# A change to a kernel

A Trainium2 kernel in Tile. Each change is traced through the code before it is run; then its result is given, and at the end why.

## The inputs

From the reference program:

~~~python
kernel_name = 'mk_gnn_resnorm_d1_gnn_r8_23a17b'
~~~

The reference program's inputs, by name, type and shape:

~~~text
x: float32 [12500, 160]
src: int32 [400000]
dst: int32 [400000]
edge_attr_4: float32 [400000, 4]
edge_attr_64: float32 [400000, 64]
node_vec1: float32 [12500, 1]
L0_gnn_lin1_ws: float32 [64, 64]
L0_gnn_lin1_wv: float32 [32, 32]
L0_gnn_fc_w1: float32 [64, 64]
L0_gnn_fc_w2: float32 [64, 224]
L0_gnn_sc_ws: float32 [64, 96]
L0_gnn_sc_wv: float32 [32, 32]
L0_gnn_lin2_ws: float32 [96, 96]
L0_gnn_lin2_wv: float32 [128, 32]
~~~

## The kernel

This version passes the check below. Parts that the changes do not touch are left out, as marked.

~~~python
import math
from contextlib import ExitStack
import concourse.bass as bass
import concourse.tile as tile
from concourse import mybir
from concourse.bass import ds
from concourse.masks import make_identity
from concourse._compat import with_exitstack
F32 = mybir.dt.float32
I32 = mybir.dt.int32
I16 = mybir.dt.int16
U8 = mybir.dt.uint8
# ... lines 13 to 17 left out
PSUM = bass.MemoryType.PSUM
P = 128
S = 64
V = 32
V3 = 3 * V
D = S + V3
# ... lines 24 to 28 left out
W = 16
Q = 4
# ... lines 31 to 33 left out
NF = 4
# ... lines 35 to 37 left out
NO = 16
NWT = 224
NPR = 2 * S + 3 * V3
ROWS = 4 * W
ROW = 4 * D
OFF_SP = (74, 67, 65, 32)
OFF_ACT = (86, 72, 70, 4)
OFF_COUNT = (0, 0)
OFF_LAST = 776
OFF_MARGIN = 2
RAWS = 25
RAW_FIRST = 30
RAW_EVERY = 30
RAW_STEPS = [RAW_FIRST + RAW_EVERY * r for r in range(RAWS)]
# ... lines 52 to 61 stand in the diff
    tc: tile.TileContext,
    x,
    xs_t,
    xv_t,
    attr,
    src,
    dst,
    dst_b,
    ea,
    es_t,
    lin1_ws,
    lin1_wv,
    fc_w1,
    fc_w2,
# ... lines 76 to 80 left out
):
    nc = tc.nc
    N = x.shape[0]
# ... lines 84 to 90 left out
    assert NP >= N - 1 + W
    consts = ctx.enter_context(tc.tile_pool(name="consts", bufs=1))
    dram = ctx.enter_context(tc.tile_pool(name="dram", bufs=1, space=bass.MemoryType.DRAM))
    h_tab = dram.tile([N, D], F32, name="h_tab")
    NG = -(-NB // NO)
# ... lines 96 to 101 left out
    rel = consts.tile([P, TT], I16, name="rel")
    rows = consts.tile([NG, NO], I32, name="rows")
    early = consts.tile([1, 1], F32, name="early")
    zero = consts.tile([P, 1], F32, name="zero")
    nc.vector.memset(zero, 0.0)
    again = consts.tile([1, 1], I32, name="again")
    redo = consts.tile([1, 1], I32, name="redo")
    loads = ctx.enter_context(tc.tile_pool(name="loads", bufs=2))
    deep = ctx.enter_context(tc.tile_pool(name="deep", bufs=4))
    ends = ctx.enter_context(ExitStack())
    ends_pool = ends.enter_context(tc.tile_pool(name="ends", bufs=1))
# ... lines 113 to 115 left out
    def quads(halves):
        out = []
        for t in range(0, max(halves), 2):
            out.append([(half, u) for half in range(2) for u in range(t, t + 2) if u < halves[half]])
# ... lines 120 to 124 left out
    if left < TT:
        assert BT <= TT - left < 2 * BT
        chunks.append((left, (BT, TT - left - BT)))
    def tile_of(c, half, u):
        if c < WIDE:
            return chunks[c][0] + half * SIDE + u
        return chunks[c][0] + u // BT * 2 * BT + half * BT + u % BT
# ... lines 132 to 137 left out
    for b in range(NB):
        j, half = place_of(b)
        assert half == len(pair_blocks.setdefault(j, []))
        pair_blocks[j].append(b)
    steps = []
    for c, (_, halves) in enumerate(chunks):
        for i, slots in enumerate(quads(halves)):
            steps.append((c, i, [(tile_of(c, half, u), half, u) for half, u in slots]))
    c, _, first_four = steps[-2]
    final = first_four + steps[-1][2]
    assert len(final) == 2 * BT - 1 and len(steps[-3][2]) == Q
# ... lines 149 to 155 left out
    steps.insert(EARLY, steps.pop(-2))
    aheads = {}
    def ahead(t):
        a0 = t // AHEAD * AHEAD
        if a0 not in aheads:
            n = min(AHEAD, TT - a0)
            idx = loads.tile([P, AHEAD], I32, name="idx")
            eat = loads.tile([P, AHEAD, 4], F32, name="eat", bufs=1)
            k = 0
            while k < n:
                g, u = divmod(a0 + k, GT)
# ... lines 167 to 176 left out
    def strided(a, k, dims):
        a = a[:, k:k + 1]
        return bass.AP(tensor=a.tensor, offset=a.offset,
# ... lines 180 to 187 left out
    def by_wide_slots(out, of, n, f):
        m = n // CT
        assert m * CT == n
        for half in range(2):
            for k in range(2):
                f(strided(out, 2 * half + k, [(CT, m), (Q, SIDE // 2)]),
                  strided(of, half * SIDE + k, [(CT, m), (2, SIDE // 2)]))
    ess = {}
    def load_chunk(c, queue=nc.sync):
# ... lines 197 to 199 left out
        es = ess[c] = loads.tile([2 * S, SIDE * P], F32, name="es")
        for half, n in enumerate(halves):
            to = es[half * S:(half + 1) * S]
            if c < WIDE:
                e0 = (t0 + half * SIDE) * P
                queue.dma_start(to, es_t[:, e0:e0 + SIDE * P])
                continue
            e0 = (t0 + half * BT) * P
            if n < BT:
                queue.dma_start(to[:, :n * P], es_t[:, e0:e0 + n * P])
# ... lines 210 to 212 left out
            queue.dma_start(
                to[:, :n * P].rearrange("c (q e) -> c q e", e=EB),
                bass.AP(tensor=full.tensor, offset=full.offset,
                        ap=[full.ap[0], [2 * EB, k], [1, EB]]))
    ident = consts.tile([P, P], F32, name="ident")
    make_identity(nc, ident)
    iota_i = ends_pool.tile([P, P], I32, name="iota_i")
    nc.gpsimd.iota(iota_i, pattern=[[1, P]], base=0, channel_multiplier=0)
    eps = consts.tile([P, 1], F32, name="eps")
    nc.vector.memset(eps, 1e-5)
    assert all(T % 6 == 0 for T in RAW_STEPS)
    raw_of = {T: r for r, T in enumerate(RAW_STEPS)}
    NC = SIDE + 2
    raw_cols = ends_pool.tile([P, RAWS, NC], I32, name="raw_cols")
    hi_of = consts.tile([P, RAWS * Q], F32, name="hi_of")
    lo_rows = consts.tile([RAWS * Q, P], F32, name="lo_rows")
    row_of = consts.tile([P, 1], F32, name="row_of")
    iota_p = consts.tile([P, P], F32, name="iota_p")
    l1v = consts.tile([V3, V3], F32, name="l1v")
    nc.vector.memset(l1v, 0.0)
    def load_raw_columns(a, b, k=0, n=NC):
        for r in range(a, b):
            t = steps[RAW_STEPS[r]][2][0][0]
            assert [u for u, _, _ in steps[RAW_STEPS[r]][2]] == [t + k for k in RAW_TILES]
        g, u = divmod(RAW_TILE0 + a * Q * RAW_EVERY + k, GT)
        assert u - (GT - Q * RAW_EVERY) * (b - a - 1) >= 0 and u + n <= GT
        of = src[g][:, u:u + n]
        nc.sync.dma_start(raw_cols[:, a:b, k:k + n],
                          bass.AP(tensor=of.tensor, offset=of.offset,
                                  ap=[of.ap[0], [P * GT - (GT - Q * RAW_EVERY), b - a], [1, n]]))
# ... lines 243 to 249 stand in the diff
    bases_row = ends_pool.tile([1, NB], I32, name="bases_row")
    whole = NB // NO
    def first_edges(b, shape):
        of = dst[0:1, BT * b:]
        return bass.AP(tensor=of.tensor, offset=of.offset,
                       ap=[[BT * NO, shape[0]], [BT, shape[1]]])
    def load_bases():
        with nc.allow_non_contiguous_dma(reason="one word per block"):
            nc.sync.dma_start(bases_row, first_edges(0, (1, NB)))
            nc.sync.dma_start(rows[:whole], first_edges(0, (whole, NO)))
            if whole < NG:
                nc.sync.dma_start(rows[whole:, :NB - whole * NO],
                                  first_edges(whole * NO, (1, NB - whole * NO)))
    U = 4
    assert U == NF and P == NF * V
    FOURS = N // (NF * P)
    ath4 = consts.tile([P, FOURS * NF], F32, name="ath4")
# ... lines 267 to 270 left out
    with tc.tile_pool(name="nodes", bufs=3) as nodes, tc.tile_pool(
        name="nodes_ps", bufs=6, space=PSUM
    ) as nps, tc.tile_pool(name="z_ps", bufs=2, space=PSUM) as zps:
        loaded = []
        def times(n, w):
            return bass.AP(tensor=w.tensor, offset=w.offset, ap=[[0, n], *w.ap])
        def load(c0):
            cn = min(CH, N - c0)
            quarters = 4 if cn == CH else 1
            assert quarters == 4 or cn <= U * P
            xa = nodes.tile([P, CH], F32, name="xa")
            nc.sync.dma_start(xa[:S, :cn], xs_t[:, c0:c0 + cn])
            nc.sync.dma_start(xa[S:, :cn], xv_t[:2 * V, c0:c0 + cn])
            xz = nodes.tile([P, U * P], F32, name="xz")
            cq = cn // quarters
            z = xv_t[2 * V:, c0:c0 + cq]
            nc.sync.dma_start(xz[:quarters * V, :cq],
                              bass.AP(tensor=z.tensor, offset=z.offset,
                                      ap=[[cq, quarters], [z.ap[0][0], V], [1, cq]]))
            loaded.append((c0, cn, quarters, cq, xa, xz))
        def load_maps():
            raw = ends_pool.tile([2 * S, NWT], F32, name="raw")
            for half in range(2):
                r = slice(half * S, (half + 1) * S)
# ... lines 295 to 297 left out
        def bases():
            base_f = ends_pool.tile([1, NB], F32, name="base_f")
            nc.vector.tensor_copy(base_f, bases_row)
            for b0 in range(0, NB, U * P):
                b1 = min(NB, b0 + U * P)
                ps = nps.tile([P, U, P], F32, name="hp").rearrange("p u c -> p (u c)")
                nc.tensor.matmul(ps[:, :b1 - b0], ones, base_f[:, b0:b1], start=True, stop=True)
                nc.scalar.copy(lo[:, b0:b1], ps[:, :b1 - b0])
# ... lines 306 to 313 left out
        at = consts.tile([P, NT], F32, name="at")
        nc.scalar.dma_start(at, attr)
        l1 = consts.tile([P, P], F32, name="l1")
# ... lines 317 to 328 left out
        ath = consts.tile([P, NT], F32, name="ath")
# ... lines 330 to 333 left out
        nc.vector.tensor_copy(spread[:, :, P - V:P], ident.rearrange("p (b k) -> p k b", k=NF))
# ... lines 335 to 342 left out
        load(starts[0])
        load_raw_columns(4, RAWS)
        for c0 in starts[1:3]:
            load(c0)
        kept_rows = []
        for r in range(RAWS):
            rg = kept.tile([P, Q, D], F32, name="raw_rows")
            for t, k in enumerate(RAW_TILES):
                nc.gpsimd.indirect_dma_start(
                    out=rg[:, t, :], out_offset=None, in_=x,
                    in_offset=bass.IndirectOffsetOnAxis(ap=raw_cols[:, r, k:k + 1], axis=0))
            kept_rows.append((r, rg))
        def store_raw(n):
            for _ in range(n):
                r, rg = kept_rows.pop(0)
# ... lines 358 to 364 left out
        scales.append((l1v, l1v, 1.0 / math.sqrt(V)))
        scs = consts.tile([S, V3], F32, name="scs")
        nc.sync.dma_start(scs, sc_ws)
        scales.append((scs, scs, 1.0 / math.sqrt(S)))
        scv = consts.tile([V3, V3], F32, name="scv")
        nc.vector.memset(scv, 0.0)
        wv3 = ends_pool.tile([V3, V], F32, name="wv3")
        nc.sync.dma_start(wv3, times(3, sc_wv))
        for i in range(3):
            r = slice(i * V, (i + 1) * V)
            scales.append((scv[r, r], wv3[r], 1.0 / math.sqrt(V)))
# ... lines 376 to 378 left out
            of_l2[name] = ends_pool.tile([P, n, w.shape[1]], F32, name=name)
            for a in range(4):
                nc.sync.dma_start(of_l2[name][a * V:(a + 1) * V],
                                  w.rearrange("(b r) c -> r b c", r=V))
        al_s = 0.25 / math.sqrt(96)
        al_v = 0.25 / math.sqrt(128)
        maps = [("s", 0, ("w1a", "w1b"), lin2_ws, 0, 0, al_s)]
        maps += [("v", 0, (f"B{i}",), lin2_wv, S, i * V, al_v) for i in range(3)]
        for i, j, l in CYC:
            maps += [("s", 1 + i, (f"C{i}",), lin2_ws, S, 0, al_s / math.sqrt(3)),
                     ("v", 1 + i, ("w2a", "w2b"), lin2_wv, 0, i * V, al_v),
                     ("v", 1 + i, (f"D{j}",), lin2_wv, S + V, l * V, -al_v / math.sqrt(2)),
                     ("v", 1 + i, (f"D{l}",), lin2_wv, S + V, j * V, al_v / math.sqrt(2))]
# ... lines 392 to 404 stand in the diff
            ps = nps.tile([P, U, P], F32, name="hp").rearrange("p u c -> p (u c)")
            nc.tensor.transpose(ps[:RAWS * Q, :P], lo_of, ident)
            nc.scalar.copy(lo_rows, ps[:RAWS * Q, :P])
        def scale():
            nc.vector.tensor_copy(iota_p, iota_i)
            part = ends_pool.tile([P, RAWS * Q], I32, name="part")
            parts = part.rearrange("p (r a b) -> p r a b", a=2, b=2)
            of = bass.AP(tensor=raw_cols.tensor, offset=raw_cols.offset,
                         ap=[raw_cols.ap[0], [NC, RAWS], [SIDE, 2], [1, 2]])
            nc.vector.tensor_scalar(parts, of, P.bit_length() - 1, None,
                                    op0=OP.logical_shift_right)
            nc.vector.tensor_copy(hi_of, part)
            nc.vector.tensor_scalar(parts, of, P - 1, None, op0=OP.bitwise_and)
            nc.vector.tensor_copy(lo_of, part)
            diagonal = ends_pool.tile([P, P], F32, name="diagonal")
            nc.vector.tensor_mul(diagonal, ident, iota_p)
# ... lines 421 to 426 left out
            for m, of, by in scales:
                nc.vector.tensor_scalar_mul(m, of, by)
        for block, c0 in enumerate(starts):
# ... lines 430 to 436 left out
            first = c0 // P
            full = cn // P
            fours = cn == CH
            assert not fours or c0 + cn <= FOURS * NF * P
            by = at4 if fours else at
            for t0 in range(0, nt, U):
# ... lines 443 to 449 left out
                nc.vector.tensor_mul(
                    ht[:, t0:t0 + k, :P], ps[:, :k],
                    by[:, first + t0:first + t0 + k, None].to_broadcast([P, k, P]))
                if t0 + k < nt <= t0 + U:
                    n = cn - full * P
                    nc.vector.tensor_scalar(ht[:n, full, :P], ps[:n, full - t0],
                                            at[:n, first + full:first + full + 1], None, op0=OP.mult)
# ... lines 457 to 464 left out
            if quarters == 4:
                nc.vector.tensor_mul(
                    ht[:, :, P:].rearrange("p (q u) c -> p u q c", q=4), pz,
                    by[:, first:first + 4 * U].rearrange("p (q u) -> p u q", q=4)[:, :, :, None]
                    .to_broadcast([P, U, 4, V]))
            else:
                nc.vector.tensor_mul(ht[:, :full, P:], pz[:, :full, 0],
                                     at[:, first:first + full, None].to_broadcast([P, full, V]))
            if cn > full * P:
                n = cn - full * P
                nc.vector.tensor_scalar(ht[:n, full, P:], pz[:n, full, 0],
                                        at[:n, first + full:first + full + 1], None, op0=OP.mult)
# ... lines 477 to 485 left out
            if block + 3 < len(starts):
                load(starts[block + 3])
# ... lines 488 to 495 left out
    def relative(out, of, b0, m):
        l = lo[:, b0:b0 + 1]
        nc.vector.tensor_tensor(
            out, of, bass.AP(tensor=l.tensor, offset=l.offset,
# ... lines 500 to 508 left out
    for t in range(T0 + by_slots(rel[:, T0:], dt[:, T0:], TT - T0,
                                 lambda o, i, b0, m: relative(o, i, T0 // BT + b0, m)), TT):
# ... lines 511 to 515 left out
    acc = sums.tile([V3, 2, NP], F32, name="acc")
    ZP = 16
    assert NP % ZP == 0
    def clear(k):
        c = slice(k * (NP // ZP), (k + 1) * (NP // ZP))
        nc.scalar.copy(acc[:, :, c], zero[:V3, :, None].to_broadcast([V3, 2, NP // ZP]))
    def hidden(pool, psum, es, halves, t0, n):
        ph = psum.tile([2 * S, Q * P], F32, name="ph", tag="misc")
        hid = pool.tile([2 * S, Q * P], F32, name="hid", bufs=3)
        ends = [max(0, min(n, m - t0)) for m in halves]
        assert ends[0] >= ends[1]
# ... lines 527 to 533 left out
    def gather(pool, idx):
        hg = pool.tile([P, Q, D], F32, name="hg")
        for t, i in enumerate(idx):
            nc.gpsimd.indirect_dma_start(
                out=hg[:, t, :], out_offset=None, in_=h_tab,
                in_offset=bass.IndirectOffsetOnAxis(ap=i, axis=0))
        return hg
    def weights(both, b, hid, slots):
        pw = both[b]
        n = len(slots)
        for t in sorted(range(n), key=lambda t: (slots[t][1], slots[t][0])):
            half, c = slots[t]
            r = slice(half * S, (half + 1) * S)
# ... lines 547 to 549 left out
    def products(pool, pw, hg, n, between=None):
        pr = pool.tile([P, Q, NPR], F32, name="pr", bufs=3)
        full = pr[:, :n, PIECE["w2a"] * V:]
        two = bass.AP(tensor=full.tensor, offset=full.offset,
                      ap=[full.ap[0], full.ap[1], [(PIECE["w1a"] - PIECE["w2a"]) * V, 2], [1, S]])
        nc.vector.tensor_mul(
            two,
            pw[:, :n, :2 * S].rearrange("p t (k c) -> p t k c", k=2),
            hg[:, :n, None, :S].to_broadcast([P, n, 2, S]))
        if between:
            between.pop(0)()
        for k, first in enumerate(("D0", "C0", "B0")):
            first = PIECE[first] * V
            nc.vector.tensor_mul(
                pr[:, :n, first:first + V3].rearrange("p t (i c) -> p t i c", i=3),
                pw[:, :n, None, 2 * S + k * V:2 * S + (k + 1) * V].to_broadcast([P, n, 3, V]),
                hg[:, :n, S:].rearrange("p t (i c) -> p t i c", i=3))
            if between:
                between.pop(0)()
        return pr
    def select(pool, r, e):
        oh = pool.tile([P, W], F32, name="oh")
        nc.vector.tensor_tensor(oh, r.to_broadcast([P, W]), iota, op=OP.is_equal)
        sel = pool.tile([P, 1, 4, W], F32, name="sel1")
        nc.vector.tensor_mul(sel, oh[:, None, None, :].to_broadcast([P, 1, 4, W]),
                             e[:, None, :, None].to_broadcast([P, 1, 4, W]))
        return sel
    sorted_eat = {}
    def by_slot(t):
        a0, _, eat = ahead(t)
        if a0 not in sorted_eat:
            n = min(AHEAD, TT - a0)
            eas = loads.tile([P, AHEAD, 4], F32, name="eas")
            if a0 + n <= WIDE * CT:
                by_wide_slots(eas, eat, n, nc.scalar.copy)
                m = n
            else:
                assert a0 >= WIDE * CT
                m = by_slots(eas, eat, n, lambda o, i, b0, m: nc.scalar.copy(o, i))
            for k in range(m, n):
                o = slot_of[a0 + k] - a0
                nc.scalar.copy(eas[:, o], eat[:, k])
            sorted_eat[a0] = eas
        return sorted_eat[a0]
    def one_hot(pw, tiles):
        n = len(tiles)
        t0 = slot_of[tiles[0][0]]
        oh = pw[:, :n, NWT:NWT + W]
        nc.vector.tensor_tensor(oh, rel[:, t0:t0 + n, None].to_broadcast([P, n, W]),
                                pw[:, 0:1, NWT + W:].to_broadcast([P, n, W]), op=OP.is_equal)
        return oh
    def select_quad(pool, oh, tiles, by=None):
        n = len(tiles)
        u = slot_of[tiles[0][0]] % AHEAD
        e = by_slot(tiles[0][0])[:, u:u + n]
        if by is not None:
            scaled = pool.tile([P, Q, 4], F32, name="scaled", bufs=1)
            nc.vector.tensor_mul(scaled, e, by[:, :, None].to_broadcast([P, Q, 4]))
            e = scaled
        sel = pool.tile([P, Q, 4, W], F32, name="sel", bufs=3)
        nc.vector.tensor_mul(
            sel[:, :n], oh[:, :, None, :].to_broadcast([P, n, 4, W]),
            e[:, :, :, None].to_broadcast([P, n, 4, W]))
        return sel
# ... lines 614 to 638 stand in the diff
        return pool.tile([V3, 2, NO, W], F32, name="os", bufs=1)
    def add(base, os, b):
        window = acc[:, :, ds(base, W)]
        nc.vector.tensor_add(window, window, os[:, :, b])
    def finish(fin, psum, t0, nt, p, most=NF):
        whole = nt if p == P else nt - 1
        fours = nt == NF and p == P and t0 % NF == 0 and t0 + nt <= FOURS * NF
        def nodes_in(a, nodes_of, n):
            if fours:
                return a[nodes_of, :].rearrange("(p t) d -> p t d", t=NF)
            return a[nodes_of, :].rearrange("(t p) d -> p t d", p=n)
        parts = [(slice(t0 * P, (t0 + whole) * P), slice(0, whole), P)] if whole else []
        if whole < nt:
            parts.append((slice((t0 + whole) * P, (t0 + whole) * P + p), slice(whole, nt), p))
        xts, held = [], []
        def load():
            xt = fin.tile([P, most, D], F32, name="xt", bufs=2)
            xts.append(xt)
            if whole < nt:
                nc.vector.memset(xt[:, whole], 0.0)
            for nodes_of, k, n in parts:
                nc.sync.dma_start(xt[:n, k], nodes_in(x, nodes_of, n))
        def turn(k):
            if not held:
                for name, shape in (("sg", [V3]), ("y", [D]), ("st", [6]), ("mv", [2]),
                                    ("rs", []), ("nm", [])):
                    held.append(fin.tile([P, NF, *shape], F32, name=name)[:, :most])
            sg, y = held[:2]
            c = (t0 + k) * P
            half = (ath4 if fours else ath)[:, t0 + k:t0 + k + 1]
            pp = psum.tile([P, 2, V3], F32, name="pp", tag="misc")
            for m in range(2):
                of = (acc[:, m, t0 * P:(t0 + NF) * P].rearrange("c (p k) -> c k p", k=NF)[:, k]
                      if fours else acc[:, m, c:c + P])
                nc.tensor.transpose(pp[:, m], of, ident[:V3, :V3])
            nc.scalar.activation(sg[:, k], pp[:, 0], AF.Tanh, scale=half)
            def rest():
                gated(pp, sg[:, k], half, xts[0][:, k], y[:, k])
# ... lines 677 to 700 left out
        return load, [lambda k=k: turn(k) for k in range(nt)] + [
            moments, root, scales, lambda: norm(0, 2), lambda: norm(2, 4), lambda: None, store]
    def gated(pp, sg, half, xt, y):
# ... lines 704 to 709 left out
        nc.vector.scalar_tensor_tensor(y[:, :S], pp[:, 0, :S], half, xt[:, :S],
                                       op0=OP.mult, op1=OP.add)
        nc.vector.scalar_tensor_tensor(
            y[:, S:].rearrange("p (c i) -> p c i", i=3),
            pp[:, 1].rearrange("p (i c) -> p c i", i=3), half,
            xt[:, S:].rearrange("p (c i) -> p c i", i=3), op0=OP.mult, op1=OP.add)
    def finish_last(fin, psum, y_pool, y_tag, t0, nt, p):
# ... lines 717 to 724 left out
        sg = fin.tile([P, NF, V3], F32, name="sg")
# ... lines 726 to 729 left out
        def turn(k):
            c = (t0 + k) * P
            pp = turned_of[k] = psum.tile([P, 2, V3], F32, name="pp", tag="misc")
            for m in range(2):
                nc.tensor.transpose(pp[:, m], acc[:, m, c:c + P], ident[:V3, :V3])
            nc.scalar.activation(sg[:, k], pp[:, 0], AF.Tanh, scale=ath[:, t0 + k:t0 + k + 1])
        def rest(k):
            half = ath[:, t0 + k:t0 + k + 1]
            pp = turned_of.pop(k)
# ... lines 739 to 744 left out
            nc.vector.scalar_tensor_tensor(y[:, k], y[:, k], half, xt[:, k], op0=OP.mult, op1=OP.add)
# ... lines 746 to 759 left out
    def finish_again(fin, late, psum, t, p):
        window = late.tile([V3, 2, NO, W], F32, name="os", bufs=1).rearrange(
            "c m n w -> c m (n w)")[:, :, :P]
        nc.vector.tensor_copy(window, acc[:, :, ds(t * P, P)])
        half = fin.tile([P, NF], F32, name="rs")[:, 0:1]
        nc.vector.tensor_copy(half, ath[:, ds(t, 1)])
# ... lines 766 to 769 left out
        pp = psum.tile([P, 2, V3], F32, name="pp", tag="misc")
        for m in range(2):
            nc.tensor.transpose(pp[:, m], window[:, m], ident[:V3, :V3])
        sg = fin.tile([P, NF, V3], F32, name="sg")[:, 0]
        nc.scalar.activation(sg, pp[:, 0], AF.Tanh, scale=half)
        y = fin.tile([P, NF, D], F32, name="y")[:, 0]
        gated(pp, sg, half, xt, y)
# ... lines 777 to 787 left out
    END = len(steps) - 14
# ... lines 789 to 791 left out
    with tc.tile_pool(
        name="fin", bufs=1
    ) as fin, tc.tile_pool(
        name="late", bufs=2
    ) as late, tc.tile_pool(name="edge", bufs=2) as edge, tc.tile_pool(name="off", bufs=1) as off_pool, tc.tile_pool(name="raw", bufs=1) as raw_pool, tc.tile_pool(name="pw_ps", bufs=1, space=PSUM) as pw_ps, tc.tile_pool(
        name="pa_ps", bufs=2, space=PSUM
    ) as pa_ps, tc.tile_pool(name="misc_ps", bufs=2, space=PSUM) as misc_ps:
# ... lines 799 to 804 left out
        def farthest(pool):
# ... lines 806 to 808 left out
            def both():
                nc.vector.tensor_scalar(far[:, 0:1], far[:, 0:1], -float(W - 1), None, op0=OP.add)
                nc.vector.tensor_scalar(far[:, 1:2], far[:, 1:2], -1.0, None, op0=OP.mult)
                nc.vector.tensor_tensor(far[:, 0:1], far[:, 0:1], far[:, 1:2], op=OP.max)
                pf = misc_ps.tile([1, P], F32, name="pf", tag="misc")
                nc.tensor.transpose(pf, far[:, 0:1], ident)
# ... lines 815 to 828 left out
        class Off:
            def __init__(self, name, engine, first, every, lead, lot, lots, count, last, last_of):
                self.name, self.engine = name, engine
                self.lot, self.lots = lot, lots
                self.steps = [first + every * k for k in range(count)]
                self.plan = [(T, range(Q), T - lead, T - OFF_MARGIN) for T in self.steps]
                start = (self.steps[-1] + every if count else OFF_LAST) - lead
                self.plan.append((EARLY, last, start, OFF_LAST))
# ... lines 837 to 839 left out
                self.flat = h_tab.bitcast(U8).rearrange("n d -> (n d)")
            def begin(self, T, slots):
                tiles = [steps[T][2][k][0] for k in slots]
                g, u = divmod(tiles[0], GT)
                if tiles == [tiles[0] + k for k in RAW_TILES] and u + NC <= GT:
                    cols = loads.tile([P, NC], I32, name="cols")
                    nc.sync.dma_start(cols, src[g][:, u:u + NC])
                    return strided(cols, 0, [(SIDE, 2), (1, 2)])
                cols = loads.tile([P, NC], I32, name="cols")[:, :Q]
                nc.vector.memset(cols, 0.0) if len(tiles) < Q else None
                k = 0
                while k < len(tiles):
                    g, u = divmod(tiles[k], GT)
# ... lines 853 to 858 left out
            def byte(self, cols):
                at_byte = loads.tile([P, Q], F32, name="at_byte", bufs=1)
# ... lines 861 to 863 left out
            def turn(self, at_byte):
                pl = misc_ps.tile([Q, P], F32, name="pl", tag="misc")
                nc.tensor.transpose(pl, at_byte, ident)
# ... lines 867 to 869 left out
            def fetch(self, T, slots, line):
# ... lines 871 to 877 left out
                def lot(at, k, p0):
# ... lines 879 to 882 left out
                    for j, v in enumerate(values):
                        row = self.engine.dma_start(
                            hs[p0 + j:p0 + j + 1, k].bitcast(U8),
                            self.flat[ds(v, ROW)].rearrange("(o d) -> o d", o=1))
# ... lines 887 to 890 left out
                def every():
                    for at, k in enumerate(slots):
# ... lines 893 to 895 left out
            def rows(self, n):
                hs, landed, name = self.of.pop(n)
# ... lines 898 to 900 left out
                tc.declare_no_dep(wait.ins, group=name,
                                  reason="it waits for the semaphore that every row adds to")
                return hs
            def prepare(self, n):
                for T, slots, start, until in self.plan:
# ... lines 906 to 911 left out
                    if n == start:
                        self.todo.append((start, until, len(slots) * P,
                                          self.fetch(T, slots, self.line), [0]))
            def step(self, n, lot):
# ... lines 916 to 924 left out
                if done[0] == total:
                    assert next(every, None) is None
                    self.todo.pop(0)
        turned_rows = {}
        attrs = {}
        def fetch_raw(n):
            if n + RAW_AHEAD in raw_of:
                T = n + RAW_AHEAD
                rg = raw_pool.tile([P, Q, D], F32, name="rg", tag="rows", bufs=1)
                nc.sync.dma_start(rg.rearrange("p t d -> p (t d)"), raw_tab[raw_of[T]])
                attrs[T] = [rg]
        def raw_stage(T, k):
            r = raw_of[T]
            def flat():
                return raw_pool.tile([P, Q * P], F32, name="flat", bufs=2)
            if k == 0:
                pb = misc_ps.tile([P, Q * P], F32, name="pb", tag="misc")
                for t in range(Q):
                    nc.tensor.matmul(pb[:, t * P:(t + 1) * P],
                                     ident[:RAWS * Q, r * Q + t:r * Q + t + 1].to_broadcast([RAWS * Q, P]),
                                     lo_rows, start=True, stop=True)
                by_lo = flat()
                nc.vector.tensor_scalar(by_lo, pb, row_of, None, op0=OP.is_equal)
                attrs[T].append(by_lo)
            elif k == 1:
                by_lo = attrs[T].pop()
                pat = misc_ps.tile([P, Q, P], F32, name="pat", tag="misc")
# ... lines 952 to 954 left out
                ae = raw_pool.tile([P, Q], F32, name="ae", bufs=1)
# ... lines 956 to 959 left out
                attrs[T].append(ae)
            elif k in (2, 3):
# ... lines 962 to 964 left out
                pt = misc_ps.tile([P, Q * P], F32, name="prt", tag="misc")
                for t in range(Q):
                    nc.tensor.transpose(pt[:m, t * P:(t + 1) * P], rg[:, t, c], ident)
                xt = flat()
                nc.scalar.copy(xt[:m], pt[:m])
                attrs[T].append(xt)
            else:
                if k == 4:
                    turned_rows[T] = raw_pool.tile([P, Q, D], F32, name="hr", tag="rows", bufs=1)
                c = slice(0, S) if k == 4 else slice(S, D)
                m = c.stop - c.start
                xt = attrs[T].pop(2)
                ph = misc_ps.tile([P, Q, m], F32, name="prh", tag="misc")
# ... lines 978 to 980 left out
                nc.scalar.copy(turned_rows[T][:, :, c], ph)
        stage_at = {}
        for T in RAW_STEPS:
            free = [n for n in range(T - RAW_AHEAD + 3, T)
                    if n % 2 and n % SB not in (MAP_STEP, MAP_STEP + 1)]
            for k, n in enumerate(free[-6:]):
                stage_at[n] = T, k
        def raw_stages(n, of):
            if n in stage_at and stage_at[n][1] in of:
                raw_stage(*stage_at[n])
        def hide(n):
            if n >= len(steps):
                return
            c, i, _ = steps[n]
            if i % 2:
                return
            load_chunk(c)
            hids[c, i // 2] = hidden(edge, misc_ps, ess[c], chunks[c][1], 2 * i, 4)
        CHN = 500
        def self_connection(c0):
# ... lines 1001 to 1007 stand in the diff
            def part(k, w):
                p = misc_ps.tile([V3, CHN], F32, name="psc", tag="misc")
                nc.tensor.matmul(p[:, :cn], w, held[k][:, :cn], start=True, stop=True)
                return lambda: nc.vector.tensor_add(acc[:, k, c0:c0 + cn], acc[:, k, c0:c0 + cn],
# ... lines 1012 to 1037 stand in the diff
                turns.clear()
                maps_due.append((n + 1, done))
        def bases_of(blocks):
            at_base = {}
            run = sorted(blocks)
            while run:
                m = 1
                while m < len(run) and run[m] == run[0] + m and run[m] % NO:
                    m += 1
                _, values = nc.values_load_multi_w_load_instructions(
                    rows[run[0] // NO:run[0] // NO + 1, run[0] % NO:run[0] % NO + m], engines=[ENG.DVE], min_val=0, max_val=N - 1,
                    skip_runtime_bounds_check_because="every entry of dst is the index of a node")
                at_base.update(zip(run[:m], values))
                run = run[m:]
# ... lines 1052 to 1058 stand in the diff
            return part, to_add
        def output(n, blocks):
            while adds:
                for a in add_up(adds[0][0]):
                    add(*a)
            part, to_add = halves_of(blocks, sums_of(late), bases_of(blocks))
            part(0)
            def rest(n):
                part(1)
                to_add(n)
            if n < END:
                rests_due.append((n + 1, rest))
            else:
                rest(n)
        assert NB % 2 == 0
        ended = set()
        added = [0] * NB
        def sum_up(n, tiles, pr, sel):
            for slot, (t, half, _) in sorted(enumerate(tiles), key=lambda k: (k[1][2], k[1][1])):
                b = t // BT
                j, of_half = place_of(b)
                assert of_half == half
                if j not in pas:
                    pas[j] = pa_ps.tile([P, 512], F32, name="pa")
                added[b] += 1
                stop = added[b] == min(BT, TT - b * BT)
                add_tile(pas[j], half, sel, slot, pr[:, slot], start=(added[b] == 1), stop=stop)
# ... lines 1086 to 1089 left out
        def add_up(n):
            if not adds or adds[0][0] > n:
                return []
            _, b, os, k, base = adds.pop(0)
            waiting.discard(b)
            return [(base, os, k)]
# ... lines 1096 to 1102 left out
        def load_job():
            if to_do:
                load, job = finish(fin, misc_ps, *to_do[0])
                load()
                loaded_job.append(job)
        def begin():
            if to_do and not turning and not doing:
                t, nt, p = to_do[0]
                end = (t + nt - 1) * P + p
                if settled(end):
                    to_do.pop(0)
                    job = loaded_job.pop()
# ... lines 1115 to 1117 left out
        with tc.manual_schedule(
            engines={ENG.PE, ENG.DVE, ENG.Activation, ENG.Pool, ENG.SP}):
            for b in range(2):
                nc.vector.tensor_copy(pw_both[b][:, 0, NWT + W:], iota)
# ... lines 1122 to 1130 left out
            pieces = list(range(0, N, CHN))
            products_due = []
            checks = farthest(late)
            by_act = Off("act", nc.scalar, *OFF_ACT, 3, OFF_COUNT[1], (0, 1), None)
            by_sp = Off("sp", nc.sync, *OFF_SP, 1, OFF_COUNT[0], (2,), by_act)
            assert [t for t, _, _ in steps[EARLY][2]] == [TT - 2, TT - 1, TT - 3]
            offs = by_sp, by_act
            of_off = {T: off for off in offs for T in off.steps}
            assert len(of_off) == len(by_sp.steps) + len(by_act.steps)
            assert not set(of_off) & set(raw_of)
            for n, (c, i, tiles) in enumerate(steps[:-2]):
# ... lines 1142 to 1151 left out
                hg = (by_act.rows(n) if n == EARLY
                      else of_off[n].rows(n) if n in of_off
                      else turned_rows.pop(n) if n in raw_of
                      else gather(deep, [index(t) for t, _, _ in tiles]))
                raw_stages(n, (0, 1))
                if products_due:
                    products_due.pop(0)()()
                pw = next_weights(hids[c, i // 2], [(half, u - i // 2 * 4) for _, half, u in tiles])
                rests = [turning.pop(0)() for _ in range(min(len(turning), 1 if n < END else 2))]
                rest = rests[0] if rests else None
                step_on = not rest and doing.pop(0) if doing and not rest else None
                if n == EARLY:
                    turn_last, rest_last, end_last = finish_last(fin, misc_ps, raw_pool, "rows",
                                                                 *last_job)
                if n == EARLY + 1:
                    assert settled((last_job[0] + 1) * P)
                    turn_last(0)
                oh = one_hot(pw, tiles)
                pr = products(edge, pw, hg, len(tiles), [lambda: None, rest or (lambda: None)])
                sel = select_quad(edge, oh, tiles, attrs.pop(n)[1] if n in raw_of else None)
                for f in rests[1:]:
                    f()
                if n == EARLY + 1:
                    rest_last(0)
                for _ in range(2 if n < END else 6):
                    for a in add_up(n):
                        add(*a)
                if step_on:
                    step_on()
                    if n >= END:
                        for f in doing[:1]:
                            doing.pop(0)()
                begin()
                waits.append((tiles, pr, sel))
                while n <= EARLY and len(waits) > (2 if n < END else 1):
                    sum_up(n, *waits.pop(0))
                by_act.step(n, 0)
                hide(n + 4)
                by_act.step(n, 1)
                raw_stages(n, (2, 3, 4, 5))
                for rest_of, in due(rests_due, n):
                    rest_of(n)
                for blocks, in due(maps_due, n):
# ... lines 1195 to 1202 stand in the diff
                if n == END:
# ... lines 1204 to 1210 stand in the diff
            nc.gpsimd.drain()
            left = [blocks for blocks in range(NB - 10, NB)]
            at_base = bases_of(left)
            def weights_of(k):
                c, i, tiles = both[k]
                return next_weights(hids[c, i // 2],
                                    [(half, u - i // 2 * 4) for _, half, u in tiles])
            def products_of(k, pw):
                tiles = both[k][2]
                oh = one_hot(pw, tiles)
                pr = products(edge, pw, hgs[k], len(tiles))
                return tiles, pr, select_quad(edge, oh, tiles)
            def add_all():
                while adds:
                    for a in add_up(adds[0][0]):
                        add(*a)
            pws = [weights_of(0)]
            after, early_ones = waits[1], waits[0]
# ... lines 1229 to 1249 stand in the diff
            part, to_add = halves_of(blocks, os, at_base, b0=first)
            part(0)
            part(1)
            rest_last(1)
            to_add(n)
            add_all()
            assert not waiting and not pas and len(ended) == NB
            turn_last(2)
            rest_last(2)
            end_last()
        with tc.If(n_redo > 0):
            n_again = nc.values_load(again[0:1, 0:1], min_val=0, max_val=G)
            for t in range(BT):
                nc.sync.dma_start(of_tile[0].rearrange("(b t) -> b t", t=BT)[:, t:t + 1],
                                  first_edges(0, (1, NB)).rearrange("o b -> b o"))
            with tc.For_i(0, n_again, 1) as g, tc.For_i(0, GT, 1) as k:
                t = g * GT + k
                idx = loads.tile([P, 1], I32, name="idx1", bufs=1)
                nc.sync.dma_start(idx, src[ds(g, 1), :, ds(k, 1)].rearrange("o p t -> p (o t)"))
                eat = loads.tile([P, 4], F32, name="eat1", bufs=1)
                nc.sync.dma_start(eat, ea[ds(g, 1), :, ds(k, 1)].rearrange("o p t k -> p (o t k)"))
                base0 = loads.tile([P, 1], I32, name="base1", bufs=1)
                nc.sync.dma_start(base0, of_tile[0:1, ds(t, 1)].to_broadcast([P, 1]))
                to = loads.tile([P, 1], I32, name="to1", bufs=1)
                nc.sync.dma_start(to, dst[:, ds(t, 1)])
                line = loads.tile([1, P], I32, name="line1", bufs=1)
                with nc.allow_non_contiguous_dma(reason="one tile's destinations"):
                    nc.sync.dma_start(line, dst[:, ds(t, 1)].rearrange("p o -> o p"))
                ends = loads.tile([1, 2], I32, name="ends1", bufs=1)
                for k, op in enumerate((OP.min, OP.max)):
                    nc.vector.tensor_reduce(ends[:, k:k + 1], line, AX.X, op)
                nc.sync.dma_start(least, ends[:, 0:1])
                low = loads.tile([P, 1], I32, name="low1", bufs=1)
                nc.sync.dma_start(low, least.to_broadcast([P, 1]))
                es = loads.tile([2 * S, SIDE * P], F32, name="es")
                nc.sync.dma_start(es[:S, :P], es_t[:, ds(t * P, P)])
                hid = hidden(edge, misc_ps, es, (1, 0), 0, 1)
# ... lines 1287 to 1289 left out
                had = edge.tile([P, 2], F32, name="had", bufs=1)
                nc.vector.tensor_tensor(r, to, base0, op=OP.subtract)
                nc.vector.tensor_scalar(had[:, 0:1], r, 0.0, None, op0=OP.is_ge)
                nc.vector.tensor_scalar(had[:, 1:2], r, float(W), float(2 * NP), op0=OP.is_lt,
                                        op1=OP.mult)
                nc.vector.tensor_mul(had[:, 0:1], had[:, 0:1], had[:, 1:2])
                nc.vector.tensor_tensor(r, to, low, op=OP.subtract)
                nc.vector.tensor_add(r, r, had[:, 0:1])
                first = nc.values_load(ends[0:1, 0:1], min_val=0, max_val=N - 1)
                last = nc.values_load(ends[0:1, 1:2], min_val=0, max_val=N - 1)
                with tc.For_i(first, last + 1, W) as base:
                    base = nc.s_assert_within(
                        base, 0, N - 1, skip_runtime_bounds_check_because="it is at most `last`")
# ... lines 1303 to 1316 stand in the diff
                finish_again(fin, late, misc_ps, t, P)
            finish_again(fin, late, misc_ps, tiles_of_nodes - 1, last_job[2])
_WEIGHTS = ["lin1_ws", "lin1_wv", "fc_w1", "fc_w2", "sc_ws", "sc_wv", "lin2_ws", "lin2_wv"]
def kernel(**inputs):
    import numpy as _np
    import concourse.bacc as _bacc
    import concourse.tile as _tile
    from concourse import mybir as _mybir
    from concourse.bass_utils import run_bass_kernel_spmd as _run
    def given(name):
        return _np.asarray(inputs[name])
    x, src, dst = given("x"), given("src"), given("dst")
    n, e = x.shape[0], src.shape[0]
    nt = -(-(n - 1 + W) // P)
# ... lines 1331 to 1333 left out
    laid = {
        "x": x,
        "xs_t": x[:, :S].T,
        "xv_t": x[:, S:].reshape(n, V, 3).transpose(2, 1, 0).reshape(V3, n),
# ... lines 1338 to 1347 left out
    for name, a in laid.items():
        a = _np.ascontiguousarray(a)
        arrays[f"in_{name}_dram"] = a
        args.append(nc.dram_tensor(f"in_{name}_dram", a.shape, _mybir.dt.from_np(a.dtype),
                                   kind="ExternalInput").ap())
    args.append(nc.dram_tensor("out_0_dram", x.shape, F32, kind="ExternalOutput").ap())
# ... lines 1354 to 1357 left out
~~~

## The check

Each version is built for the chip and then run in the instruction-level simulator with its race detector on. The run must end, and the outputs must be finite and agree with the reference within bounds. A version can fail by a data race, a semaphore race, a deadlock, NaN or inf, wrong values, a read of memory that it has not written, or a refusal by the build. The simulator fills memory that was never written with NaN and refuses most reads of bytes that still belong to an earlier tile. Tile gives a tile its slot at its first write; tiles of one tag take their slots in the order in which the code first writes them, while other ready work may be reordered; a deadlock over slots is found when the kernel is built.

## Change 1, to the kernel above

~~~diff
--- before.py
+++ after.py
@@ -52,10 +52,11 @@
 RAW_TILES = (0, 1, SIDE, SIDE + 1)
 RAW_TILE0 = Q * RAW_FIRST
 RAW_AHEAD = 18
-MAP_STEP = 4
+MAP_STEP = 2
 CYC = [(i, (i + 1) % 3, (i + 2) % 3) for i in range(3)]
 PIECE = {k: n for n, k in enumerate(
-    ("w2a", "w2b", "D0", "D1", "D2", "C0", "C1", "C2", "w1a", "w1b", "B0", "B1", "B2"))}
+    ("w2a", "w2b", "C0", "C1", "C2", "B0", "B1", "B2", "w1a", "w1b", "D0", "D1", "D2"))}
+PAIRS = -(-len(PIECE) // 2)
 @with_exitstack
 def gnn_kernel(
     ctx: ExitStack,
@@ -243,7 +244,7 @@
     w1 = consts.tile([2 * S, 2 * S], F32, name="w1")
     nc.vector.memset(w1, 0.0)
     w2 = consts.tile([2 * S, NWT], F32, name="w2")
-    l2 = consts.tile([P, 11, V3], F32, name="l2")
+    l2 = consts.tile([P, 12, V3], F32, name="l2")
     nc.vector.memset(l2, 0.0)
     share = ends_pool.tile([1, NB], I32, name="share")
     nc.gpsimd.iota(share, pattern=[[RATE, NB]], base=0, channel_multiplier=0)
@@ -392,13 +393,13 @@
         terms = {}
         for to, part, pieces, w, r0, c0, by in maps:
             for k, piece in enumerate(pieces):
-                four, at_p = divmod(PIECE[piece], 4)
-                m = terms.setdefault((to, part, four), len(terms))
-                at_r = at_p * V
+                two, at_p = divmod(PIECE[piece], 2)
+                m = terms.setdefault((to, part % 2, two), len(terms))
+                at_r = at_p * S + part // 2 * V
                 r = l2[at_r:at_r + V, m, c0:c0 + w.shape[1]]
                 of = of_l2["w2s" if w is lin2_ws else "w2v"]
                 scales.append((r, of[at_r:at_r + V, r0 // V + k], by))
-        assert len(terms) == 11
+        assert len(terms) == 12
         iota = iota_p[:, :W]
         lo_of = ends_pool.tile([P, RAWS * Q], F32, name="lo_of")
         def turn_lo():
@@ -614,25 +615,22 @@
     def add_tile(pa, half, sel, t, pr, start, stop):
         nc.tensor.matmul(pa[half * ROWS:(half + 1) * ROWS, :NPR],
                          sel[:, t].rearrange("p k w -> p (k w)"), pr, start=start, stop=stop)
-    def turned(psum, sa, tt, t3, b, n, beside=nc.scalar.copy):
-        pt = psum.tile([P, 512], F32, name="pt", tag="misc")
-        k = n * ROWS
-        for four in range(4):
-            c = min(P, NPR - four * P)
-            nc.tensor.transpose(pt[:c, four * P:four * P + k], sa[:k, four * P:four * P + c],
-                                ident[:k, :k])
-        by = pt.rearrange("c (f b k n) -> c f k b n", f=4, b=2, k=4)
-        nc.scalar.copy(tt[:, :6, b:b + n].rearrange("c (f k) b n -> c f k b n", f=2),
-                       by[:, :2, 1:, :n])
-        beside(tt[:, 6, b:b + n], by[:, 2, 0, :n])
-        beside(t3[:, b:b + n], by[:V, 3, 0, :n])
-    def second(psum, tt, t3, nb, os, k, b0=0):
+    def turned(pa, tr, b, n):
+        for half in range(n):
+            rows_of = pa[half * ROWS:(half + 1) * ROWS, :NPR].rearrange("r (m c) -> r m c", c=V)
+            for k in range(2):
+                m = (len(PIECE) + 1 - k) // 2
+                of = rows_of[:, k:k + 1]
+                of = bass.AP(tensor=of.tensor, offset=of.offset,
+                             ap=[of.ap[0], [2 * of.ap[1][0], m], of.ap[2]])
+                nc.vector.transpose(tr[k * S:(k + 1) * S, b + half, :m], of)
+    def second(psum, tr, nb, os, k, b0=0):
         po = psum.tile([V3, NO, W], F32, name="po", tag="misc")
         of = [key for key in terms if key[0] == "sv"[k]]
-        for n, (to, part, four) in enumerate(of):
-            assert part and four < 2 or not part and four >= 2
-            a, b = (tt[:, four * 3 + part - 1 if part else 6], P) if four < 3 else (t3, V)
-            nc.tensor.matmul(po[:, :nb], l2[:b, terms[to, part, four]], a[:, b0:b0 + nb],
+        for n, (to, part, two) in enumerate(of):
+            b = P if two < len(PIECE) // 2 else S
+            nc.tensor.matmul(po[:, :nb], l2[:b, terms[to, part, two]],
+                             tr[:b, b0:b0 + nb, two, part * W:(part + 1) * W],
                              start=(n == 0), stop=(n == len(of) - 1))
         nc.scalar.copy(os[:, k, b0:b0 + nb], po[:, :nb])
     def sums_of(pool):
@@ -1001,7 +999,7 @@
             cn = min(CHN, N - c0)
             held = []
             def load(of, rows):
-                xc = loads.tile([V3, CHN], F32, name="xc", bufs=1)[:rows]
+                xc = raw_pool.tile([P, Q * P], F32, name="flat", bufs=2)[:rows]
                 nc.sync.dma_start(xc[:, :cn], of[:, c0:c0 + cn])
                 held.append(xc)
                 return lambda: None
@@ -1012,26 +1010,22 @@
                                                     p[:, :cn])
             def pause():
                 return lambda: None
-            return [lambda: load(xs_t, S), *[pause] * 9, lambda: part(0, scs),
-                    lambda: load(xv_t, V3), *[pause] * 9, lambda: part(1, scv)]
+            return [lambda: load(xs_t, S), *[pause] * 7, lambda: part(0, scs),
+                    lambda: load(xv_t, V3), *[pause] * 7, lambda: part(1, scv)]
         pas = {}
         tts = {}
         turns = []
-        maps_due, rests_due, turns_due, adds = [], [], [], []
+        slot0 = [0]
+        maps_due, rests_due, adds = [], [], []
         def due(queue, n):
             out = []
             while queue and queue[0][0] <= n:
                 out.append(queue.pop(0)[1:])
             return out
         def close(j, n):
-            sa = late.tile([P, NPR], F32, name="sa")
-            nc.scalar.copy(sa, pas.pop(j)[:, :NPR])
-            turns_due.append((n + (2 if n < END else 1), j, sa))
-        def turn_blocks(n, j, sa, beside=nc.scalar.copy, b0=0):
-            if not turns and not b0:
-                tts[0] = late.tile([P, 7, NO, W], F32, name="tt", bufs=1)
-                tts[1] = late.tile([V, NO, W], F32, name="t3", bufs=1)
-            turned(misc_ps, sa, tts[0], tts[1], b0 + len(turns), 2, beside)
+            if not turns and not slot0[0]:
+                tts[0] = late.tile([P, NO, PAIRS, V], F32, name="tr", bufs=1)
+            turned(pas.pop(j), tts[0], slot0[0] + len(turns), 2)
             turns.extend(pair_blocks[j])
             if len(turns) == NO or NB - 2 * j - 2 in (10, 4, 0):
                 done = list(turns)
@@ -1052,7 +1046,7 @@
             return at_base
         def halves_of(blocks, os, at_base, b0=0):
             def part(k):
-                second(misc_ps, tts[0], tts[1], len(blocks), os, k, b0)
+                second(misc_ps, tts[0], len(blocks), os, k, b0)
             def to_add(n):
                 adds.extend((n + (2 if n < END else 1), b, os, b0 + k, at_base[b])
                             for k, b in enumerate(blocks))
@@ -1195,8 +1189,6 @@
                     map_steps.append(n)
                     assert n >= END or n % SB == MAP_STEP
                     output(n, blocks)
-                for j, sa in due(turns_due, n):
-                    turn_blocks(n, j, sa)
                 by_act.step(n, 2)
                 if n % 30 == 0 and pieces:
                     products_due.extend(self_connection(pieces.pop(0)))
@@ -1204,7 +1196,7 @@
                     n_redo = nc.values_load(redo[0:1, 0:1], min_val=0, max_val=1)
             assert not pieces and not products_due
             assert not to_do and not turning and not doing, (to_do, turning, doing)
-            assert not adds and not maps_due and not rests_due and not turns_due
+            assert not adds and not maps_due and not rests_due
             n += 1
             both = steps[-2:]
             hgs = [gather(deep, [index(t) for t, _, _ in tiles]) for _, _, tiles in both]
@@ -1229,21 +1221,17 @@
             sum_up(n, *after)
             sum_up(n, *early_ones)
             pws.append(weights_of(1))
-            for j, sa in due(turns_due, n + 1):
-                turn_blocks(n, j, sa)
             add_all()
             os = sums_of(late)
             (blocks,), = due(maps_due, n + 1)
             part, to_add = halves_of(blocks, os, at_base)
-            first = len(blocks)
+            first = slot0[0] = len(blocks)
             sum_up(n, *products_of(0, pws[0]))
             sum_up(n, *products_of(1, pws[1]))
             part(0)
             part(1)
             to_add(n)
             add_all()
-            for j, sa in due(turns_due, n + 1):
-                turn_blocks(n, j, sa, nc.vector.tensor_copy, b0=first)
             assert settled((last_job[0] + 2) * P)
             turn_last(1)
             (blocks,), = due(maps_due, n + 1)
@@ -1303,14 +1291,11 @@
                     pa = pa_ps.tile([P, 512], F32, name="pa")
                     sel = select(late, r, eat)
                     add_tile(pa, 0, sel, 0, pr[:, 0], start=True, stop=True)
-                    sa = late.tile([P, NPR], F32, name="sa")
-                    nc.scalar.copy(sa[:ROWS], pa[:ROWS, :NPR])
-                    tt = late.tile([P, 7, NO, W], F32, name="tt", bufs=1)
-                    t3 = late.tile([V, NO, W], F32, name="t3", bufs=1)
-                    turned(misc_ps, sa, tt, t3, 0, 1)
+                    tr = late.tile([P, NO, PAIRS, V], F32, name="tr", bufs=1)
+                    turned(pa, tr, 0, 1)
                     os = sums_of(late)
                     for k in range(2):
-                        second(misc_ps, tt, t3, 1, os, k)
+                        second(misc_ps, tr, 1, os, k)
                     add(base, os, 0)
                     nc.vector.tensor_scalar_add(r, r, -float(W))
             with tc.For_i(0, tiles_of_nodes - 1, 1) as t:
~~~

### Trace

1. Hunks in order.
 - Constants: `MAP_STEP` 4→2, `PIECE` reordered, `PAIRS` = 7.
 - `l2` widens to 12 matrices. The map build is keyed by `(to, part % 2, two)` with rows `at_p * S + part // 2 * V`.
 - `turned` becomes VectorE 32x32 transposes from PSUM `pa` into SBUF `tr`. `second` reads `tr`.
 - `self_connection` moves `xc` into tag "flat" (`raw_pool`, 2 bufs), with 7 pauses in place of 9.
 - `close` loses `sa` and `turns_due`, and transposes at once into `tts[0]`, tag "tr", `bufs=1`. `slot0` replaces `b0`.
 - `halves_of` passes `tts[0]` to `second`. The loop and the tail lose the `turns_due` calls.
 - The redo path uses `tr`.

2. Do the reordered pieces still fill `pr`? w2a=0, C0=2, B0=5, w1a=8, D0=10. The first multiply uses step (8-0)*32 = 256, so it fills columns 0..63 and 256..319. The three others fill D 320..415, C 64..159 and B 160..255. All 416 columns are written once.

3. Is the count 12 right?
 - s keys: (0,4) from w1; (1,1), (0,1) and (1,2) from C0, C1 and C2. That is 4.
 - v keys: (0,2) and (0,3) from B; (1,0) and (0,0) from w2; (1,5), (1,6), (0,6) and (0,5) from D. That is 8.
 - The sum is 12, which the assert accepts.
 - Row collisions in the matrix (v,1,5): D1 at part 1 takes row 64, D0 at part 3 takes row 32, D1 at part 3 takes row 96. They are disjoint. In (v,1,0), w2 at part 1 takes 0 and 64, and at part 3 takes 32 and 96. Also disjoint. The remaining rows are zero from the memset of `l2`.

4. Does the transpose land where `second` looks?
 - The Trainium skill's VectorE page says the transpose works on independent 32x32 blocks.
 - A half of `pa` has 64 rows (k, w). Row block 0 holds k=0,1 and block 1 holds k=2,3. Piece 2m+k' goes to partitions k'*64 + block*32 + c, free position `[b, m, (part%2)*16 + w]`. This agrees with `at_r` and with `part * W:(part + 1) * W`.
 - For k=0 the count is 7 and for k=1 it is 6. So `tr[64:, :, 6]` is never written, and `b = P if two < len(PIECE) // 2 else S` reads only 64 rows when two = 6. That closes it.

5. Are engines and memories legal? VectorE reads PSUM in fp32 and writes SBUF, with starts at partitions 0 and 64, each of 64 partitions and one PSUM input. TensorE reads `tr` as a moving operand, 16*16 = 256 columns at most. The PSUM page allows 512. No objection.

6. Does "flat" run short? The `self_connection` list is load, 7 pauses, part, load, 7 pauses, part: 18 entries, consumed at steps 30q+1 to 30q+18. Raw stages use six of the odd steps in T-15..T-1, with at most two dropped for `MAP_STEP` (T-15 is then one of them), so the first falls at 30q+17 or later. There at most one `xc` and one `flat` are alive, and there are two slots. Closed.

7. When does each pair close? `len(final) == 2 * BT - 1` with at most 8 tiles suits BT = 4, or BT = 3. For BT = 4, a pair is 8 tiles, two steps, and a group of NO = 16 blocks is 8 pairs, 16 steps. `waits` pops when longer than 2, so step k is summed at n = k+2. Pair j closes at n = 2j+3: pair 0 at 3, pair 7 at 17, pair 8 at 19. Cross-check: the old path had turn due at 19 and maps at 20, and 20 % 16 = 4, the old `MAP_STEP`. The new one has maps due at 18, and 18 % 16 = 2, the new constant. For BT = 3 (12 steps per group) the last pair closes at 13 and the next at 15, the same two-step distance. The lines in `sum_up` that call `close` are left out, but both constants fix its step.

8. Does `tts[0]` still mean the group's tile when each half is mapped?
 - n = 17: `close(7, 17)` makes the transposes for slots 14 and 15. `len(turns) == NO`, so `turns.clear()` and `maps_due.append((n + 1, done))`, that is 18.
 - n = 18: `output` calls `part(0)`, reading group 0's `tr`. Since n < END, `rests_due.append((n + 1, rest))` puts `part(1)` at 19.
 - n = 19: in the loop body `sum_up(n, *waits.pop(0))` stands above `for rest_of, in due(rests_due, n)`. So pair 8 closes first: `if not turns and not slot0[0]` holds, and `tts[0] = late.tile([P, NO, PAIRS, V], F32, name="tr", bufs=1)` replaces the entry. Its first two slots are transposed from pair 8.
 - Then `rest` runs `part(1)`, whose body is `second(misc_ps, tts[0], len(blocks), os, k, b0)`. `tts[0]` is looked up at this call, so it is the new tile, with nb = 16 and b0 = 0.

9. Did the old order avoid this? There, maps ran at 20 and the rest at 21, while pair 8 closed at 19 with its turn due at 21. At 21 `due(rests_due, n)` came before the `turns_due` loop, so `part(1)` was issued on the old `tt` and only then was a new tile made. The removed two-step delay and the removed place at the foot of the loop carried that order. Nothing printed replaces it.

10. What does `part(1)` meet? The new `tr` has slots 0 and 1 written (blocks 16, 17), slots 2..15 not. With `bufs=1` it takes the old tile's slot: the old tile's last reader is now the `part(0)` matmuls, so the wait for the slot ends and no deadlock follows. The matmul reads `tr[:b, 0:16, two, ...]`. Slots 2..15 there hold bytes written under the previous tile. The check refuses most reads of bytes that still belong to an earlier tile. Were it not refused, slots 0 and 1 would put blocks 16 and 17 into the vector half of blocks 0 and 1, giving wrong values.

11. Other places. In the tail, `slot0[0] = len(blocks)` keeps the last four blocks in the same `tr` behind the ten, and `part` calls follow each close in order, so it closes. The redo path allocates its own `tr` and reads only slot 0, which `turned(pa, tr, 0, 1)` wrote. Space: `tr` is 14336 bytes and `l2` adds 384, against 3328 + 7168 + 1024 + 2000 removed, a growth of about 1200. The total cannot be formed.

12. Weighing: the layout, counts and operands hold. The stale lookup in step 8 depends on the order in which the code is written, not on timing, and recurs at each full group mapped before `END`; it comes first at the first group. The forecast is a refused read of another tile's bytes in `part(1)`, with wrong values ranked behind it.

Verdict before the run: it reads memory that it has not written, or goes out of bounds (chance of passing: 7 in 100).

### Result

The version read memory that it had not written, or went out of bounds.

~~~text
RuntimeError: Attempt to read data for sbuf tensor tr_1531 (id: 168) accessed memory that's potentially conflicting with
  - tr_1043 (line 1027, id: 118)
~~~

## Trying a fix

Step 8 found this fault and step 10 its read: `tr_1531` is the next group's tile in the single slot, whose unwritten blocks still hold bytes of `tr_1043`. `part(1)` must be issued before `sum_up` can close another pair. Binding the old tile alone would leave its reader behind the new tile's first write.

~~~diff
--- before.py
+++ after.py
@@ -1177,4 +1177,6 @@
                             doing.pop(0)()
                 begin()
+                for rest_of, in due(rests_due, n):
+                    rest_of(n)
                 waits.append((tiles, pr, sel))
                 while n <= EARLY and len(waits) > (2 if n < END else 1):
@@ -1184,6 +1186,4 @@
                 by_act.step(n, 1)
                 raw_stages(n, (2, 3, 4, 5))
-                for rest_of, in due(rests_due, n):
-                    rest_of(n)
                 for blocks, in due(maps_due, n):
                     map_steps.append(n)
~~~

The second half now reads the old `tr` before a close replaces it, so the one slot passes on in code order and no buffer is added. Addition dates stay at `n + 2`. The `po` tile is used earlier in the code, but its copy follows at once. What remains is a fault hidden behind the first, such as an end-phase order in left-out lines, a wrong map or a late release; these weigh moderately. Chance of passing: 82 in 100.

The patched version passed the check.

The run bears out step 8's order as the fault. The patched version was not run on a chip. Both hunks are one move, which cures the fault; it gives up the old place of `part(1)` behind `sum_up`, `hide` and `raw_stages` in the code. "must be issued before `sum_up`" is too strong: binding the old tile with a second slot would order it too, space permitting. The `maps_due` loop still stands below `sum_up` and relies on the spacing of closes.

## Why change 1 failed

The deciding rule, that most reads of bytes that still belong to an earlier tile are refused, is the check's. Before the change, the two-step delay in `turns_due`, and its loop's place below that of `rests_due`, kept `part(1)` ahead of the next tile. The message does not name the reading instruction. That it is in `part(1)` is borne out by the patch, which moves nothing but the loop that calls `part(1)`, and passes. A chip would be harmed too: by the code, the vector half would be computed from the next group's first two blocks and stale slots (not run).

The trace in hindsight. The forecast was right. Steps 8 to 10 decided it, and the result settles the refusal in step 10. The patched version bears out step 9: with one slot, what protects the read is that the rest is issued before the next tile is made. Step 7 rested partly on left-out lines: the value of BT and the place where `close` is called were inferred. Recounted with four of a pair's eight tiles in each step, its 3, 17, 18 and 19 agree with `MAP_STEP = 2`; its other case, BT = 3, gives 13, 14 and 15, with the same order. The key count of 4 and 8, and the growth of about 1200 (14336 + 384 - 13520), also hold. Step 11 has one false number: `close` cuts a group where `NB - 2 * j - 2 in (10, 4, 0)`, so the last four blocks stand behind six, not behind ten; ten is both groups together, and its conclusion on the tail is unchanged. Step 10's block numbers (16 and 17, 0 and 1) are not supported: `tile_of` puts half 1 of a wide chunk `SIDE` tiles after half 0, so a pair's blocks are neighbours only if `SIDE` equals BT, and both values are left out. The slots are what matters there, and they hold.

To carry over. When a change removes a delay before a shared name such as `tts[0]` is rebound, check every deferred closure that looks the name up at call time: it must run before the rebinding, or hold the old tile itself.
